# A change to a kernel

A Trainium2 kernel in raw Bass. Each change is traced through the code before it is run; then its result is given, and at the end why.

## The kernel

This version passes the check below. Parts that the changes do not touch are left out, as marked.

~~~python
import numpy as np
import concourse.bass as bass
from concourse import mybir
ALU = mybir.AluOpType
ACT = mybir.ActivationFunctionType
AX_X = mybir.AxisListType.X
F32 = mybir.dt.float32
F32R = mybir.dt.float32r
I32 = mybir.dt.int32
P = 128
D = 512
KT = D // P
EDGES = 2048
ET = EDGES // P
EQ = 4
HEADS = 8
DH = D // HEADS
PAIRS = HEADS // 2
PW = 2 * (DH + 1)
E0 = 8
F0 = 1024
TOP0 = max(P * 2 // E0, 1)
EG = P // TOP0
GROUPS = E0 // EG
CHUNKS0 = F0 // D
# ... lines 26 to 28 left out
NE = E1 + 1
CHUNK = [(0, 512), (512, 512), (1024, F1 - 1024)]
NC = len(CHUNK)
FT = -(-F1 // P)
JOIN = 3
JOINED = NE // JOIN * JOIN - (NE % JOIN == 0) * JOIN
assert NE - JOINED == 2
ALONE = JOIN
CARRY = [F1 * j // P * P for j in range(1, JOIN)]
CARRY = [0] + [F1 * j - c for j, c in zip(range(1, JOIN), CARRY)] + [0]
TILES = [(F1 + CARRY[j]) // P for j in range(JOIN - 1)] + [-(-(F1 + CARRY[JOIN - 1]) // P), FT]
LAST_ROWS = [P] * (JOIN - 1) + [F1 + CARRY[JOIN - 1] - (TILES[JOIN - 1] - 1) * P, F1 - (FT - 1) * P]
H_COLS = max(FT * P, F1 + max(CARRY))
DOWN = [[(0, 3), (3, 3), (6, 3), (9, n - 9)] for n in TILES]
HT_CHUNK = [[(0, 4), (4, 4), (8, n - 8)] for n in TILES]
W3_UNITS = len(DOWN[0])
UNITS = 2 * KT + W3_UNITS
SLOTS = 5
SMALL = (3 * ET, 2 * KT, 4, KT * E0, KT * E1, E1)
SETS = 2 * GROUPS * CHUNKS0
PAIRS_N = 6
SLOT = 3 * D
LN_EPS = 1e-5
ATT_EPS = 1e-6
LEAK = 0.01
TINY = 1e-37
def even(n):
    return n + n % 2
def up32(n):
    return -(-n // 32) * 32
def gps_kernel(nc, x, small_in, gcn_w, mlp_w, mlp_b, wq0, wk0, wv0, w1_0, b1_0, w2_0, b2_0,
# ... lines 60 to 65 left out
    def slot_at(i):
        return base + size_set * i
    def place(name, shape, dt, at):
        return nc.alloc_sbuf_tensor_at(name, shape, dt, offset=at)
    class Cursor:
        def __init__(self, at):
            self.at = at
        def __call__(self, name, shape, dt=F32):
            t = place(name, shape, dt, self.at)
            self.at += up32(int(np.prod(shape[1:])) * 4)
            return t
    w_set = [place(f"w_set{i}", [P, KT, EG, D], F32, slot_at(i)) for i in range(SLOTS)]
# ... lines 78 to 92 left out
    wk1_sb = c("wk1_sb", [P, KT, D])
# ... lines 94 to 96 left out
    wout_sb = c("wout_sb", [P, KT, D])
# ... lines 98 to 110 left out
    x1 = d("x1", [P, D])
    at_x2 = d.at
    x2 = d("x2", [P, D])
    x3 = x0
    xn = d("xn", [P, D])
    xnT = d("xnT", [P, KT, P])
    at_xT = d.at
    xT_hi = d("xT_hi", [P, KT, P], F32R)
    xT_lo = d("xT_lo", [P, KT, P], F32R)
# ... lines 120 to 123 left out
    ident = d("ident", [P, P])
# ... lines 125 to 128 left out
    group_rows = d("group_rows", [E0, GROUPS, P])
# ... lines 130 to 134 left out
    def part(i):
        return small_sb[:, sum(SMALL[:i]):sum(SMALL[:i + 1])]
# ... lines 137 to 144 left out
    dst_f = d("dst_f", [P, ET])
    ew_hi = d("ew_hi", [P, ET], F32R)
    ew_lo = d("ew_lo", [P, ET], F32R)
    stats = d("stats", [P, 6])
    mean_var = d("mean_var", [P, 2])
    var_eps = d("var_eps", [P, 1])
    rstd = d("rstd", [P, 1])
# ... lines 152 to 162 left out
    b2_rows = place("b2_rows", [E0, D], F32, at_rank)
# ... lines 164 to 178 left out
    mixT = gcnT
# ... lines 180 to 187 left out
    scatter = [f(f"scatter{g}", [P, P]) for g in range(GROUPS)]
    exT = [f(f"exT{g}", [P, KT, P]) for g in range(GROUPS)]
    mid = f("mid", [P, D])
    midT = [f(f"midT{r}", [P, KT, P]) for r in range(CHUNKS0)]
    unit_out = f("unit_out", [P, D])
    assert max(d.at, e.at, f.at) <= nc.sbuf_usable_end, (d.at, e.at)
    ps = nc.alloc_psum_tensor("ps", [P, 8, 512], F32)
    def bank(i):
        return ps[:, i, :]
    def tiles(i):
        return ps[:, i, :].rearrange("p (t n) -> p t n", t=KT)
    def row_of(i):
        return ps[:, i:i + NC, :].rearrange("p b n -> p (b n)")[:, 0:F1]
    def poly_bank(k):
        return bank(6 - k % 2)[:, 3 * P:4 * P]
    def sem(name):
        return nc.alloc_semaphore(name)
# ... lines 205 to 209 left out
    ld_set = [[sem(f"ld_set{i}_{t}") for t in range(KT)] for i in range(SLOTS)]
# ... lines 211 to 217 left out
    xn_ready, xnT_ps, xnT_ready = sem("xn_ready"), sem("xnT_ps"), sem("xnT_ready")
# ... lines 219 to 221 left out
    q_ps, k_ps, v_ps = sem("q_ps"), sem("k_ps"), sem("v_ps")
# ... lines 223 to 231 left out
    tok_ready, hot_gate_ready, gather_ps, exT_ready = sem("tok_ready"), sem("hot_gate_ready"), sem("gather_ps"), sem("exT_ready")
    gateT_ps, scatter_ready = sem("gateT_ps"), sem("scatter_ready")
    mid_ready, midT_ps, midT_ready = sem("mid_ready"), sem("midT_ps"), sem("midT_ready")
    ffn_used, unit_ready, ffn0_ps, x2_ready = sem("ffn_used"), sem("unit_ready"), sem("ffn0_ps"), sem("x2_ready")
    gnn1_ps, mixT_ps, mixT_ready, wout_ps = sem("gnn1_ps"), sem("mixT_ps"), sem("mixT_ready"), sem("wout_ps")
    x_hi_ready, x_lo_ready = sem("x_hi_ready"), sem("x_lo_ready")
    gate1_ps, negmax1_ready, exp1_ready, weights_ready = sem("gate1_ps"), sem("negmax1_ready"), sem("exp1_ready"), sem("weights_ready")
# ... lines 239 to 242 left out
    N_CONSTS = 7
    RANK_STEPS = 4
    def row(v):
        return v.rearrange("(a n) -> a n", a=1)
    def set_no(g, r, w):
        return 2 * CHUNKS0 * g + CHUNKS0 * w + r
    def loads_of(n):
        return 16 * (n // SLOTS + 1)
    def used_of(n, t):
        return KT * n + t + 1
    def kind_of(e):
        return e % JOIN if e < JOINED else ALONE
    def unit_w1(e, k):
        return k if isinstance(e, int) and e == 0 else UNITS * e - KT + k
    def unit_w2(e, k):
        if isinstance(e, int) and e in (0, NE - 1):
            return unit_w1(e, KT + k)
        return UNITS * e - KT + 2 * KT + k
    def unit_w3(e, u):
        if isinstance(e, int) and e >= NE - 2:
            return UNITS * (NE - 1) - KT + KT * (e - NE + 4) + u
        return UNITS * e + UNITS + u
    def pair_of_w1(e, k):
        return (k if isinstance(e, int) and e == 0 else k - KT) % PAIRS_N
    def pair_of_w2(e, k):
        if isinstance(e, int) and e in (0, NE - 1):
            return pair_of_w1(e, KT + k)
        return (k + KT) % PAIRS_N
    def pair_of_w3(e, u):
        if isinstance(e, int) and e >= NE - 2:
            return (KT * (e - NE + 3) + u) % PAIRS_N
        return u % PAIRS_N
    block = nc.Block()
    with block as blk:
        @blk.sync
        def _(sp):
# ... lines 279 to 286 left out
            def load_set(g, r, w, t):
                slot = set_no(g, r, w) % SLOTS
                source = (w1_0, w2_0)[w]
                sp.dma_start(w_set[slot][:, t], source[g, r, :, t]).then_inc(ld_set[slot][t], 16)
# ... lines 291 to 316 left out
            for t, (to, w, landed) in enumerate(((wk1_sb, wk1, ld_k), (wq1_sb, wq1, ld_q), (wv1_sb, wv1, ld_v),
                                                 (gnn_w_sb, gnn_w, ld_gnn_w))):
                sp.wait_ge(ffn_used, used_of(set_no(0, 1, 1), t))
                sp.dma_start(to[:], w).then_inc(landed, 16)
            sp.wait_ge(ffn_used, used_of(set_no(1, 0, 0), 0))
            sp.dma_start(wout_sb[:], wout).then_inc(ld_wout, 16)
            def load_up(raw, landed, w, k):
                sp.dma_start(raw[k][:], w[P * k:P * k + P, :]).then_inc(landed[k], 16)
            def load_down(e, u, kind):
                t0, n = DOWN[kind][u]
                w = w3[bass.ds(e, 1)].rearrange("a p t n -> (a p) t n")
                sp.dma_start(w3_raw[u][:, 0:n], w[:, t0:t0 + n]).then_inc(ld_down[u], 16)
            def one(w, i):
                return w[bass.ds(i, 1)].rearrange("a r n -> (a r) n")
            def next_w1(e):
                for k in range(KT):
                    sp.wait_ge(lo_ready, unit_w1(e - 1, k) + 1)
                    load_up(w1_raw, ld_up[0], one(w1, e - 1), k)
            def next_w2(e):
                for k in range(KT):
                    sp.wait_ge(lo_ready, unit_w2(e - 1, k) + 1)
                    load_up(w2_raw, ld_up[1], one(w2, e - 1), k)
            def next_w3(e, kind):
                for u in range(W3_UNITS):
                    sp.wait_ge(lo_ready, unit_w3(e - 1, u) + 1)
                    load_down(e, u, kind)
            sp.wait_ge(ffn_used, used_of(SETS - 1, KT - 1))
            sp.dma_start(gnn_b_all[:], row(gnn_b).to_broadcast([P, D])).then_inc(ld_l1_rows, 16)
            sp.dma_start(bout_all[:], row(bout).to_broadcast([P, D])).then_inc(ld_l1_rows, 16)
            for k in range(KT):
# ... lines 347 to 374 left out
        def _(pool):
            pg = nc.gpsimd
            n = [0]
            def then(ins):
                n[0] += 1
                ins.then_inc(pool_seq, 1)
                pool.wait_ge(pool_seq, n[0])
# ... lines 382 to 395 left out
            pg.affine_select(out=v, in_=v, compare_op=ALU.not_equal, fill=1.0, base=0,
                             pattern=[[-1, E0], [0, TOP0]], channel_multiplier=1).then_inc(consts, 1)
            def rsqrt_var(l):
                pool.wait_ge(var_ready, l + 1)
                pg.tensor_tensor(rstd[:], var_eps[:], neg_half[:], ALU.pow).then_inc(rstd_ready, 1)
            pool.wait_ge(consts, 2)
            rsqrt_var(0)
            pool.wait_ge(deg_ready, 1)
            pg.tensor_tensor(deg[:, 1:2], deg[:, 0:1], neg_half[:], ALU.pow).then_inc(dinv_ready, 1)
            rsqrt_var(1)
            rsqrt_var(2)
            def clear_pads(pairs):
                for i in pairs:
                    pg.memset(s_hi[i][:, F1:even(F1)].bitcast(F32), 0.0).then_inc(pads, 1)
                    pg.memset(s_lo[i][:, F1:even(F1)].bitcast(F32), 0.0).then_inc(pads, 1)
            pool.wait_ge(ffn0_ps, GROUPS)
            clear_pads(range(4))
            pool.wait_ge(q_ps, 2)
            clear_pads(range(4, 5))
            pool.wait_ge(y_ps, 2)
            clear_pads(range(5, PAIRS_N))
            rsqrt_var(3)
        @blk.scalar
        def _(act):
# ... lines 420 to 422 left out
            for r in range(CHUNKS0):
                act.dma_start(b1_rows[r][:], b1_0[:, D * r:D * r + D]).then_inc(ld_b, 16)
            act.dma_start(b2_rows[:], b2_0).then_inc(ld_b, 16)
            def copy_xnT(l, i):
                act.wait_ge(xnT_ps, l + 1)
                a.copy(xnT[:], tiles(i)).then_inc(xnT_ready, 1)
            def exp_q(l):
                act.wait_ge(negq_ready, l + 1)
                a.activation(neg_q[:], neg_q[:], ACT.Exp).then_inc(expq_ready, 1)
            def exp_k(l):
                act.wait_ge(negk_ready, l + 1)
                a.activation(neg_k[:], neg_k[:], ACT.Exp).then_inc(expk_ready, 1)
            def copy_v(l):
                act.wait_ge(v_ps, l + 1)
                v_in = bank(4).rearrange("p (h v) -> p h v", h=HEADS)
                if l == 0:
                    a.copy(v_aug[:, :, 0:DH], v_in).then_inc(v_ready, 1)
                else:
                    act.wait_ge(rstd_ready, 3)
                    a.activation(v_aug[:, :, 0:DH], v_in, ACT.Copy, scale=rstd[:]).then_inc(v_ready, 1)
            def copy_ah(i):
                act.wait_ge(ah_ps, i + 1)
                a.copy(ahT[:], tiles(1)).then_inc(ah_ready, 1)
            def leaked(layer):
                act.wait_ge(mlp_ps, layer + 1)
                a.mul(leak[:], bank(0), LEAK).then_inc(leak_ready, 1)
            copy_xnT(0, 0)
            act.wait_ge(y_ps, 1)
            a.copy(y[:], bank(1)).then_inc(y_ready, 1)
            exp_k(0)
            exp_q(0)
# ... lines 454 to 461 left out
            for g in range(GROUPS):
                for r in range(CHUNKS0):
                    act.wait_ge(ffn_used, used_of(set_no(g, r, 0), KT - 1))
                    if CHUNKS0 * g + r > 0:
                        act.wait_ge(midT_ps, CHUNKS0 * g + r)
                    a.activation(mid[:], bank(3 + CHUNKS0 * g + r), ACT.Gelu).then_inc(mid_ready, 1)
                act.wait_ge(ffn_used, used_of(set_no(g, 1, 1), KT - 1))
                a.copy(unit_out[:], bank(2)).then_inc(unit_ready, 1)
            act.wait_ge(xn_ready, 3)
            a.copy(x2[:], bank(7)).then_inc(x2_ready, 1)
            def hi_up(g, pair, raw, landed, e):
                act.wait_ge(landed, 16 * (e + 1))
                if not (isinstance(g, int) and g < PAIRS_N):
                    act.wait_ge(used, g - PAIRS_N + 1)
                a.copy(s_hi[pair][:, 0:F1], raw[:]).then_inc(hi_ready, 1)
            def hi_w1(e, k):
                hi_up(unit_w1(e, k), pair_of_w1(e, k), w1_raw[k], ld_up[0][k], e)
            def hi_w2(e, k):
                hi_up(unit_w2(e, k), pair_of_w2(e, k), w2_raw[k], ld_up[1][k], e)
            def hi_w3(e, u, kind):
                n = DOWN[kind][u][1]
                act.wait_ge(ld_down[u], 16 * (e + 1))
                act.wait_ge(used, unit_w3(e, u) - PAIRS_N + 1)
                a.copy(s_hi[pair_of_w3(e, u)][:, 0:n * D], w3_raw[u][:, 0:n].rearrange("p t n -> p (t n)")).then_inc(hi_ready, 1)
            def silu(e):
                act.wait_ge(used, unit_w1(e, KT - 1) + 1)
                if not (isinstance(e, int) and e == 0):
                    act.wait_ge(h_ready, e)
                else:
                    act.wait_ge(rstd_ready, 4)
                a.activation(act_a[:], row_of(0), ACT.Silu, scale=rstd[:]).then_inc(act_ready, 1)
            def hT_to_hi(e, c, kind):
                act.wait_ge(hT_ps, NC * e + c + 1)
                t0, n = HT_CHUNK[kind][c]
                a.copy(hT_hi[:, t0:t0 + n], tiles(NC + c)[:, 0:n]).then_inc(hT_hi_ready, 1)
            copy_xnT(2, 0)
            exp_k(1)
            copy_v(1)
            exp_q(1)
# ... lines 501 to 504 left out
            act.wait_ge(q_ps, 2)
            act.wait_ge(k_ps, 2)
            hi_w2(0, 0)
            act.wait_ge(v_ps, 2)
            act.wait_ge(y_ps, 2)
            hi_w2(0, 1)
            act.wait_ge(xnT_ps, 4)
            a.copy(xT_hi[:], tiles(4)).then_inc(x_hi_ready, 1)
            hi_w2(0, 2)
            hi_w2(0, 3)
            act.wait_ge(negmax1_ready, 1)
# ... lines 516 to 560 left out
        def _(dve):
            v = nc.vector
            n_seq = [0]
            def then(ins):
                n_seq[0] += 1
                ins.then_inc(seq, 1)
                dve.wait_ge(seq, n_seq[0])
            def variance(x_in):
                then(v.bn_stats(stats[:], x_in))
                then(v.bn_aggr(mean_var[:], stats[:]))
                v.tensor_scalar(var_eps[:], mean_var[:, 1:2], LN_EPS, None, ALU.add).then_inc(var_ready, 1)
            def normalise(l, x_in):
                dve.wait_ge(rstd_ready, l + 1)
                v.tensor_scalar(xn[:], x_in, mean_var[:, 0:1], rstd[:], ALU.subtract, ALU.mult).then_inc(xn_ready, 1)
            def layernorm(l, x_in):
                variance(x_in)
                normalise(l, x_in)
            def centre(l, x_in):
                then(v.bn_stats(stats[:], x_in))
                then(v.bn_aggr(mean_var[:], stats[:]))
                v.tensor_scalar(xn[:], x_in, mean_var[:, 0:1], None, ALU.subtract).then_inc(xn_ready, 1)
                v.tensor_scalar(var_eps[:], mean_var[:, 1:2], LN_EPS, None, ALU.add).then_inc(var_ready, 1)
            def scale_xT():
                dve.wait_ge(scale_ps, 1)
                dve.wait_ge(xnT_ready, 3)
                v.tensor_tensor(xsT[:], xnT[:], bank(5)[:, 0:P].unsqueeze(1).to_broadcast([P, KT, P]),
                                ALU.mult).then_inc(xsT_ready, 1)
            def scaled_keys():
                dve.wait_ge(k_ps, 2)
                dve.wait_ge(rstd_ready, 3)
                v.tensor_scalar(neg_k[:], bank(3), rstd[:], 0.0, ALU.mult, ALU.min).then_inc(negk_ready, 1)
                then(v.tensor_scalar(k_phi[:], bank(3), rstd[:], 0.0, ALU.mult, ALU.max))
                dve.wait_ge(expk_ready, 2)
                v.tensor_tensor(k_phi[:], k_phi[:], neg_k[:], ALU.add).then_inc(kphi_ready, 1)
            def negative(ready, i, neg, done):
                dve.wait_ge(*ready)
                v.tensor_scalar(neg[:], bank(i), 0.0, None, ALU.min).then_inc(done, 1)
            def phi(z, ready, i, neg, done):
                dve.wait_ge(*ready)
                v.scalar_tensor_tensor(z, bank(i), 0.0, neg[:], ALU.max, ALU.add).then_inc(done, 1)
            def negative_q(l):
                negative((q_ps, l + 1), 2, neg_q, negq_ready)
            def phi_q(l):
                phi(q_phi[:].rearrange("p a n -> p (a n)"), (expq_ready, l + 1), 2, neg_q, qphi_ready)
            def negative_k(l):
                negative((k_ps, l + 1), 3, neg_k, negk_ready)
            def phi_k(l):
                phi(k_phi[:], (expk_ready, l + 1), 3, neg_k, kphi_ready)
            def keep_diagonal(l):
                dve.wait_ge(kv_ps, l + 1)
                kv = ps[:, 5:7, 0:2 * PW].rearrange("p b (i c) -> p b i c", i=2)
                own = kv_diag[:].rearrange("p (b i) c -> p b i c", i=2)
                for half in range(2):
                    rows, cols = slice(DH * half, DH * half + DH), slice(PW // 2 * half, PW // 2 * half + PW // 2)
                    last = v.tensor_copy(own[rows, :, :, cols], kv[rows, :, :, cols])
                last.then_inc(kv_ready, 1)
            def attended(l):
                dve.wait_ge(att_ps, l + 1)
                o = ps[:, 3:5, 0:2 * PW].rearrange("p b (h c) -> p b h c", h=HEADS // 2)
                r = recip[:].rearrange("p (b h) -> p b h", b=2)
                then(v.tensor_scalar(r, o[:, :, :, DH], ATT_EPS, None, ALU.add))
                then(v.reciprocal(recip[:], recip[:]))
                v.tensor_tensor(mix[:].rearrange("p (b h c) -> p b h c", b=2, c=DH), o[:, :, :, 0:DH],
                                r.unsqueeze(3).to_broadcast([P, 2, HEADS // 2, DH]), ALU.mult).then_inc(mix_ready, 1)
            def leaky(layer):
                dve.wait_ge(leak_ready, layer + 1)
                v.tensor_tensor(gnn[:], bank(0), leak[:], ALU.max).then_inc(gnn_ready, 1)
            def gcn_bias(layer):
                dve.wait_ge(gcn_ps, layer + 1)
                v.tensor_tensor(gcnT[:], tiles(7), gcn_bT_sb[:, layer].unsqueeze(2).to_broadcast([P, KT, P]),
                                ALU.add).then_inc(gcn_ready, 1)
            def lo_up(g, pair, raw):
                dve.wait_ge(hi_ready, g + 1)
                v.tensor_tensor(s_lo[pair][:, 0:F1], raw[:], s_hi[pair][:, 0:F1].bitcast(F32), ALU.subtract).then_inc(lo_ready, 1)
            def lo_w1(e, k):
                lo_up(unit_w1(e, k), pair_of_w1(e, k), w1_raw[k])
            def lo_w2(e, k):
                lo_up(unit_w2(e, k), pair_of_w2(e, k), w2_raw[k])
            def lo_w3(e, u, kind):
                n = DOWN[kind][u][1] * D
                dve.wait_ge(hi_ready, unit_w3(e, u) + 1)
                pair = pair_of_w3(e, u)
                v.tensor_tensor(s_lo[pair][:, 0:n], w3_raw[u][:, 0:n // D].rearrange("p t n -> p (t n)"),
                                s_hi[pair][:, 0:n].bitcast(F32), ALU.subtract).then_inc(lo_ready, 1)
            def fill_attention():
                v.memset(kv_diag[:], 0.0)
                v.memset(v_aug[:, :, DH:DH + 1], 1.0)
# ... lines 648 to 659 left out
                def of_edge(t):
                    return t[:, EQ * q:EQ * q + EQ].bitcast(F32).unsqueeze(2).to_broadcast([P, EQ, P])
# ... lines 662 to 682 left out
            def power(k):
                dve.wait_ge(poly_ps, k)
                v.tensor_copy(poly_a[:, k], poly_bank(k)).then_inc(poly_ready, 1)
                dve.wait_ge(poly_ready, k + 1)
                then(v.scalar_tensor_tensor(polyT[:], poly_a[:, k], diff_w[:, k:k + 1], polyT[:], ALU.mult, ALU.add))
# ... lines 688 to 720 left out
            def choose(g):
# ... lines 722 to 728 left out
                v.tensor_tensor(hot_tok[g][:], iota[:, 0:TOP0].unsqueeze(1).to_broadcast([P, EG, TOP0]),
                                rank0[g][:].unsqueeze(2).to_broadcast([P, EG, TOP0]), ALU.is_equal).then_inc(tok_ready, 1)
                dve.wait_ge(tok_ready, g + 1)
                v.tensor_tensor(hot_gate[g][:], hot_tok[g][:], own.unsqueeze(2).to_broadcast([P, EG, TOP0]),
                                ALU.mult).then_inc(hot_gate_ready, 1)
            def copy_exT(g):
                dve.wait_ge(gather_ps, g + 1)
                v.tensor_copy(exT[g][:], tiles(1)).then_inc(exT_ready, 1)
            def copy_scatter(g):
                dve.wait_ge(gateT_ps, g + 1)
                v.tensor_copy(scatter[g][:], bank(1)[:, 0:P]).then_inc(scatter_ready, 1)
            def copy_midT(g, r):
                dve.wait_ge(midT_ps, CHUNKS0 * g + r + 1)
                v.tensor_copy(midT[r][:], tiles(0)).then_inc(midT_ready, 1)
            choose(0)
            copy_exT(0)
# ... lines 745 to 749 left out
            copy_scatter(1)
            copy_midT(1, 0)
            copy_midT(1, 1)
            dve.wait_ge(ffn0_ps, GROUPS)
            centre(2, bank(7))
            fill_attention()
            scale_xT()
            scaled_keys()
            dve.wait_ge(x2_ready, 1)
            dve.wait_ge(ld_l1_rows, 32)
            v.tensor_tensor(x1[:], x2[:], bout_all[:], ALU.add)
            keep_diagonal(1)
# ... lines 762 to 764 left out
            dve.wait_ge(y_ps, 2)
            v.scalar_tensor_tensor(y[:], bank(1), rstd[:], gnn_b_all[:], ALU.mult, ALU.add).then_inc(y_ready, 1)
            dve.wait_ge(mixT_ps, 1)
            v.tensor_copy(mixT[:], tiles(0)).then_inc(mixT_ready, 1)
            dve.wait_ge(gnn1_ps, 1)
            then(v.scalar_tensor_tensor(x1[:], bank(7), 0.0, x1[:], ALU.max, ALU.add))
            lo_w1(0, 0)
            lo_w1(0, 1)
            dve.wait_ge(wout_ps, 1)
            then(v.tensor_tensor(x3[:], bank(2), x1[:], ALU.add))
            centre(3, x3[:])
            v.memset(h[:, F1:even(H_COLS)], 0.0)
            lo_w1(0, 2)
            dve.wait_ge(x_hi_ready, 1)
            v.tensor_tensor(xT_lo[:], tiles(4), xT_hi[:].bitcast(F32), ALU.subtract).then_inc(x_lo_ready, 1)
            lo_w1(0, 3)
            dve.wait_ge(xnT_ps, 4)
            v.tensor_copy(xnT[:], tiles(4)).then_inc(xnT_ready, 1)
            def gated(e, kind, carries):
                dve.wait_ge(act_ready, e + 1)
                dve.wait_ge(used, unit_w2(e, KT - 1) + 1)
                if not (isinstance(e, int) and e == 0):
                    dve.wait_ge(hT_ps, NC * e)
                at = CARRY[kind]
                if at:
                    left = TILES[kind - 1] * P
                    v.tensor_copy(h[:, 0:at], h[:, left:left + at]).then_inc(carry_ready, 1)
                    dve.wait_ge(carry_ready, carries)
                v.scalar_tensor_tensor(h[:, at:at + F1], act_a[:], weights1[:, bass.ds(e, 1)], row_of(NC),
                                       ALU.mult, ALU.mult).then_inc(h_ready, 1)
            def hT_to_lo(e, c, kind):
                dve.wait_ge(hT_hi_ready, NC * e + c + 1)
                t0, n = HT_CHUNK[kind][c]
                v.tensor_tensor(hT_lo[:, t0:t0 + n], tiles(NC + c)[:, 0:n], hT_hi[:, t0:t0 + n].bitcast(F32),
                                ALU.subtract).then_inc(hT_lo_ready, 1)
            def router_max():
                dve.wait_ge(gate1_ps, 1)
                dve.wait_ge(rstd_ready, 4)
                v.tensor_copy(weights1[:, 0:1], rstd[:])
                then(v.scalar_tensor_tensor(logits1[:], bank(7)[:, 0:E1], rstd[:], gate1_b, ALU.mult, ALU.add))
                then(v.reduce_max(small[:, 2:3], logits1[:], AX_X))
                v.tensor_scalar(small[:, 0:1], small[:, 2:3], -1.0, None, ALU.mult).then_inc(negmax1_ready, 1)
# ... lines 807 to 839 left out
            def carries_by(e):
                return e // JOIN * (JOIN - 1) + e % JOIN
# ... lines 842 to 866 left out
            dve.wait_ge(used, unit_w3(last, W3_UNITS - 1) + 1)
            v.tensor_tensor(xn[:], bank(6), x3[:], ALU.add).then_inc(out_ready, 1)
        @blk.tensor
        def _(pe):
            t_ = nc.tensor
            mm = t_.matmul
            def transpose_x(l, i):
                pe.wait_ge(xn_ready, l + 1)
                for k in range(KT):
                    last = t_.transpose(tiles(i)[:, k], xn[:, P * k:P * k + P], ident[:])
                last.then_inc(xnT_ps, 1)
            def project_q(w, rows, ms=range(KT)):
                for m in ms:
                    for k in range(KT):
                        last = mm(tiles(2)[:, m], w[:, k, P * m:P * m + P], rows[:, k], start=(k == 0), stop=(k == KT - 1))
                if KT - 1 in ms:
                    last.then_inc(q_ps, 1)
            def project_kv(i, done, w, ks=range(KT)):
                for k in ks:
                    last = mm(bank(i), xnT[:, k], w[:, k], start=(k == 0), stop=(k == KT - 1))
                if KT - 1 in ks:
                    last.then_inc(done, 1)
            def keys_values(l):
                pe.wait_ge(kphi_ready, l + 1)
                pe.wait_ge(v_ready, l + 1)
                for p in range(PAIRS):
                    last = mm(ps[:, 5 + p // 2, PW * (p % 2):PW * (p % 2) + PW], k_phi[:, P * p:P * p + P],
                              v_aug[:, 2 * p:2 * p + 2].rearrange("p h c -> p (h c)"), start=True, stop=True)
                last.then_inc(kv_ps, 1)
            def attend(l):
                pe.wait_ge(kv_ready, l + 1)
                pe.wait_ge(qphi_ready, l + 1)
                for p in range(PAIRS):
                    last = mm(ps[:, 3 + p // 2, PW * (p % 2):PW * (p % 2) + PW], q_phi[:, p], kv_diag[:, p], start=True, stop=True)
                last.then_inc(att_ps, 1)
            def neighbours(rows, i, done):
                for k in range(KT):
                    last = mm(tiles(i)[:, k], rows[:, P * k:P * k + P], adjT[:], start=True, stop=True)
                last.then_inc(done, 1)
            def count_edges(q):
                pe.wait_ge(hot_ready, q + 1)
                for t in range(EQ):
                    last = mm(bank(7)[:, 0:3 * P], hot_src[q % 2][:, t], hot_dst[q % 2][:, t].rearrange("p a n -> p (a n)"),
                              start=(q == 0 and t == 0), stop=(q == ET // EQ - 1 and t == EQ - 1))
                last.then_inc(hot_used, 1)
            def power(k):
                pe.wait_ge(poly_ready, k)
                if k == 1:
                    last = t_.transpose(poly_bank(1), poly_a[:, 0], ident[:])
                else:
                    last = mm(poly_bank(k), poly_a[:, 0], poly_a[:, k - 1], start=True, stop=True)
                last.then_inc(poly_ps, 1)
            def gcn_product():
                pe.wait_ge(ld_gcn[1], 16)
                pe.wait_ge(ah_ready, 1)
                pe.wait_ge(gcn_ready, 1)
                for m in range(KT):
                    for k in range(KT):
                        last = mm(tiles(7)[:, m], gcn1_sb[:, k, P * m:P * m + P], ahT[:, k], start=(k == 0), stop=(k == KT - 1))
                last.then_inc(gcn_ps, 1)
            def mlp_bias(layer):
                mm(bank(0), ones[0:1, :], mlp_b_row[:, layer], start=True, stop=False)
            def mlp_product(layer):
                pe.wait_ge(ld_mlp[layer], 16)
                pe.wait_ge(gcn_ready, layer + 1)
                for k in range(KT):
                    last = mm(bank(0), gcnT[:, k], mlp_w_sb[layer][:, k], start=False, stop=(k == KT - 1))
                last.then_inc(mlp_ps, 1)
            def bias1(g, r):
                mm(bank(3 + CHUNKS0 * g + r), group_rows[:, g], b1_rows[r][:], start=True, stop=True)
            def bias2(g):
                mm(bank(2), group_rows[:, g], b2_rows[:], start=True, stop=True)
            def keep_warm(steps, i):
                for _ in range(steps):
                    mm(tiles(i), ident[:], ones[:].unsqueeze(1).to_broadcast([P, KT, P]), start=True, stop=True)
            pe.wait_ge(consts, 4)
            keep_warm(2, 7)
            transpose_x(0, 0)
            pe.wait_ge(xnT_ready, 1)
            pe.wait_ge(ld_k, 16)
            project_kv(3, k_ps, wk0_sb, range(2))
# ... lines 948 to 996 left out
            def gather(g):
                pe.wait_ge(tok_ready, g + 1)
                for k in range(KT):
                    last = mm(tiles(1)[:, k], xn[:, P * k:P * k + P], hot_tok[g][:].rearrange("p j t -> p (j t)"),
                              start=True, stop=True)
                last.then_inc(gather_ps, 1)
            def transpose_gate(g):
                pe.wait_ge(hot_gate_ready, g + 1)
                pe.wait_ge(exT_ready, g + 1)
                t_.transpose(bank(1)[:, 0:P], hot_gate[g][:].rearrange("p j t -> p (j t)"), ident[:]).then_inc(gateT_ps, 1)
            def ffn_up(g, r, t):
                n = set_no(g, r, 0)
                pe.wait_ge(ld_set[n % SLOTS][t], loads_of(n))
                for j in range(EG):
                    own = slice(TOP0 * j, TOP0 * j + TOP0)
                    last = mm(bank(3 + CHUNKS0 * g + r)[own], exT[g][:, t, own], w_set[n % SLOTS][:, t, j], start=False, stop=True,
                              skip_group_check=True)
                last.then_inc(ffn_used, 1)
            def transpose_mid(g, r):
                pe.wait_ge(mid_ready, CHUNKS0 * g + r + 1)
                if CHUNKS0 * g + r > 0:
                    pe.wait_ge(midT_ready, CHUNKS0 * g + r)
                for k in range(KT):
                    last = t_.transpose(tiles(0)[:, k], mid[:, P * k:P * k + P], ident[:])
                last.then_inc(midT_ps, 1)
            def ffn_down(g, r, t):
                n = set_no(g, r, 1)
                pe.wait_ge(ld_set[n % SLOTS][t], loads_of(n))
                for j in range(EG):
                    own = slice(TOP0 * j, TOP0 * j + TOP0)
                    last = mm(bank(2)[own], midT[r][:, t, own], w_set[n % SLOTS][:, t, j], start=False, stop=True,
                              skip_group_check=True)
                last.then_inc(ffn_used, 1)
            def scatter_out(g):
                pe.wait_ge(unit_ready, g + 1)
                pe.wait_ge(scatter_ready, g + 1)
                mm(bank(7), scatter[g][:], unit_out[:], start=False, stop=True, skip_group_check=True).then_inc(ffn0_ps, 1)
            pe.wait_ge(probs_ready, 1)
            for e in range(E0):
                last = t_.transpose(ps[:, 5 + e // KT, P * (e % KT):P * (e % KT) + P],
                                    probs0[:, e:e + 1].to_broadcast([P, P]), ident[:])
            last.then_inc(probs_bc, 1)
            keep_warm(2, 7)
            mm(bank(7), ident[:], x1[:], start=True, stop=True)
            gather(0)
            pe.wait_ge(exT_ready, 1)
            for t in range(KT):
# ... lines 1044 to 1047 left out
            transpose_mid(0, 0)
            pe.wait_ge(scatter_ready, 1)
            gather(1)
            pe.wait_ge(midT_ready, 1)
# ... lines 1052 to 1062 left out
            for t in range(KT):
                ffn_up(1, 0, t)
            pe.wait_ge(scatter_ready, 2)
            for t in range(KT):
                ffn_up(1, 1, t)
            transpose_mid(1, 0)
            pe.wait_ge(midT_ready, 3)
            for t in range(KT):
                ffn_down(1, 0, t)
            transpose_mid(1, 1)
            keep_warm(1, 1)
            pe.wait_ge(midT_ready, 4)
            for t in range(KT - 1):
                ffn_down(1, 1, t)
                keep_warm(1, 1)
            ffn_down(1, 1, KT - 1)
            scatter_out(1)
            keep_warm(2, 1)
            transpose_x(2, 0)
            pe.wait_ge(rstd_ready, 3)
            t_.transpose(bank(5)[:, 0:P], rstd[:].to_broadcast([P, P]), ident[:]).then_inc(scale_ps, 1)
            pe.wait_ge(xnT_ready, 3)
            pe.wait_ge(ld_k, 32)
            project_kv(3, k_ps, wk1_sb)
            pe.wait_ge(ld_v, 32)
            project_kv(4, v_ps, wv1_sb)
            pe.wait_ge(ld_q, 32)
            pe.wait_ge(xsT_ready, 1)
            project_q(wq1_sb, xsT, range(KT // 2))
# ... lines 1092 to 1102 left out
            pe.wait_ge(y_ready, 2)
            mm(bank(7), polyT[:], y[:], start=True, stop=True).then_inc(gnn1_ps, 1)
            pe.wait_ge(ld_wout, 16)
            pe.wait_ge(mixT_ready, 1)
            for k in range(KT):
                last = mm(bank(2), mixT[:, k], wout_sb[:, k], start=(k == 0), stop=(k == KT - 1))
            last.then_inc(wout_ps, 1)
            keep_warm(2, 1)
            transpose_x(3, 4)
            def up(g, pair, i, k):
                pe.wait_ge(lo_ready, g + 1)
                hi, lo = s_hi[pair], s_lo[pair]
                for c0, n in CHUNK:
                    for w in (hi, lo):
                        mm(bank(i + c0 // D)[:, 0:even(n)], xT_hi[:, k], w[:, c0:c0 + even(n)], start=(k == 0 and w is hi), stop=False)
                if isinstance(g, int) and g == 0:
                    pe.wait_ge(x_lo_ready, 1)
                for c0, n in CHUNK:
                    last = mm(bank(i + c0 // D)[:, 0:even(n)], xT_lo[:, k], hi[:, c0:c0 + even(n)], start=False, stop=(k == KT - 1))
                last.then_inc(used, 1)
            def up_w1(e, k):
                if k == 0 and not (isinstance(e, int) and e == 0):
                    pe.wait_ge(act_ready, e)
                up(unit_w1(e, k), pair_of_w1(e, k), 0, k)
            def up_w2(e, k):
                if k == 0 and not (isinstance(e, int) and e == 0):
                    pe.wait_ge(hT_lo_ready, NC * e)
                up(unit_w2(e, k), pair_of_w2(e, k), NC, k)
            def transpose_h(e, c, kind):
                pe.wait_ge(h_ready, e + 1)
                t0, n = HT_CHUNK[kind][c]
                for t in range(n):
                    last = t_.transpose(tiles(NC + c)[:, t], h[:, P * (t0 + t):P * (t0 + t) + P], ident[:])
                last.then_inc(hT_ps, 1)
# ... lines 1137 to 1150 left out
            pe.wait_ge(pads, 2 * PAIRS_N)
            pe.wait_ge(x_hi_ready, 1)
            for k in range(KT):
                up_w1(0, k)
                if k == 1:
                    pe.wait_ge(xnT_ready, 4)
                    for j in range(KT):
                        last = mm(bank(7)[:, 0:E1], xnT[:, j], gate1_w[:, j], start=(j == 0), stop=(j == KT - 1))
                    last.then_inc(gate1_ps, 1)
            for k in range(KT):
                up_w2(0, k)
            def body(e, kind):
                up_w1(e, 0)
                up_w1(e, 1)
                transpose_h(e - 1, 0, kind)
                up_w1(e, 2)
                transpose_h(e - 1, 1, kind)
                up_w1(e, 3)
                transpose_h(e - 1, 2, kind)
                for u in range(W3_UNITS):
                    down(e - 1, u, kind)
                for k in range(KT):
                    up_w2(e, k)
# ... lines 1174 to 1198 left out
def by_tile(w):
    return np.ascontiguousarray(w.reshape(-1, P, w.shape[-1]).transpose(1, 0, 2))
def down_rows(ws):
    full = np.zeros((NE, FT * P, D), ws[0].dtype)
    for e0 in range(0, JOINED, JOIN):
        rows = np.concatenate(ws[e0:e0 + JOIN])
        first = 0
        for j in range(JOIN):
            own = rows[first:first + TILES[j] * P]
            full[e0 + j, :len(own)] = own
            first += TILES[j] * P
    for e in range(JOINED, NE):
        full[e, :F1] = ws[e]
    return full.reshape(NE, FT, P, D).swapaxes(1, 2)
def laid_out(i):
# ... lines 1214 to 1218 left out
    small += [i["L0_gnn_b_gcn"].reshape(2 * KT, P).T, np.tile(i["L1_gnn_diffusion_weights"], (P, 1))]
    small += [by_tile(i[k]).reshape(P, -1) for k in ("L0_ffn_Wg", "L1_ffn_gate_w")]
    small += [np.tile(i["L1_ffn_routing_bias"], (P, 1))]
# ... lines 1222 to 1234 left out
def kernel(**inputs):
# ... lines 1236 to 1239 left out
    for name, laid in laid_out({k: np.asarray(v) for k, v in inputs.items()}).items():
        a = np.ascontiguousarray(laid)
        arrays[f"in_{name}"] = a
        args.append(nc.dram_tensor(f"in_{name}", a.shape, mybir.dt.from_np(a.dtype), kind="ExternalInput").ap())
    args.append(nc.dram_tensor("out_x", (P, D), F32, kind="ExternalOutput").ap())
# ... lines 1245 to 1248 left out
~~~

## The check

Each version is built for the chip and then run in the instruction-level simulator with its race detector on. The run must end, and the outputs must be finite and agree with the reference within bounds. A version can fail by a data race, a semaphore race, a deadlock, NaN or inf, wrong values, a read of memory that it has not written, or a refusal by the build. The simulator fills memory that was never written with NaN and refuses most reads of bytes that still belong to an earlier tile.

## Change 1, to the kernel above

~~~diff
--- before.py
+++ after.py
@@ -52,6 +52,8 @@
 ATT_EPS = 1e-6
 LEAK = 0.01
 TINY = 1e-37
+HALF = [slice(0, D // 2), slice(D // 2, D)]
+HALF_T = [slice(0, KT // 2), slice(KT // 2, KT)]
 def even(n):
     return n + n % 2
 def up32(n):
@@ -145,7 +147,7 @@
     dst_f = d("dst_f", [P, ET])
     ew_hi = d("ew_hi", [P, ET], F32R)
     ew_lo = d("ew_lo", [P, ET], F32R)
-    stats = d("stats", [P, 6])
+    stats = d("stats", [P, 12])
     mean_var = d("mean_var", [P, 2])
     var_eps = d("var_eps", [P, 1])
     rstd = d("rstd", [P, 1])
@@ -198,6 +200,15 @@
         return ps[:, i, :].rearrange("p (t n) -> p t n", t=KT)
     def row_of(i):
         return ps[:, i:i + NC, :].rearrange("p b n -> p (b n)")[:, 0:F1]
+    def half_tiles(i, b):
+        return ps[:, i + b, HALF[0]].rearrange("p (t n) -> p t n", t=KT // 2)
+    def half_bank(i):
+        return ps[:, i, HALF[0]]
+    x2_ps = [half_bank(4), half_bank(7)]
+    unit_1_ps = [half_bank(2), half_bank(3)]
+    wout_halves = [half_bank(2), half_bank(6)]
+    def both_halves(i):
+        return ps[:, i:i + 2, HALF[0]].rearrange("p b (t n) -> p b t n", t=KT // 2)
     def poly_bank(k):
         return bank(6 - k % 2)[:, 3 * P:4 * P]
     def sem(name):
@@ -232,7 +243,7 @@
     tok_ready, hot_gate_ready, gather_ps, exT_ready = sem("tok_ready"), sem("hot_gate_ready"), sem("gather_ps"), sem("exT_ready")
     gateT_ps, scatter_ready = sem("gateT_ps"), sem("scatter_ready")
     mid_ready, midT_ps, midT_ready = sem("mid_ready"), sem("midT_ps"), sem("midT_ready")
-    ffn_used, unit_ready, ffn0_ps, x2_ready = sem("ffn_used"), sem("unit_ready"), sem("ffn0_ps"), sem("x2_ready")
+    ffn_used, unit_ps, unit_ready, ffn0_ps, x2_ready = (sem(n) for n in ("ffn_used", "unit_ps", "unit_ready", "ffn0_ps", "x2_ready"))
     gnn1_ps, mixT_ps, mixT_ready, wout_ps = sem("gnn1_ps"), sem("mixT_ps"), sem("mixT_ready"), sem("wout_ps")
     x_hi_ready, x_lo_ready = sem("x_hi_ready"), sem("x_lo_ready")
     gate1_ps, negmax1_ready, exp1_ready, weights_ready = sem("gate1_ps"), sem("negmax1_ready"), sem("exp1_ready"), sem("weights_ready")
@@ -340,7 +351,7 @@
                 for u in range(W3_UNITS):
                     sp.wait_ge(lo_ready, unit_w3(e - 1, u) + 1)
                     load_down(e, u, kind)
-            sp.wait_ge(ffn_used, used_of(SETS - 1, KT - 1))
+            sp.wait_ge(unit_ps, 2)
             sp.dma_start(gnn_b_all[:], row(gnn_b).to_broadcast([P, D])).then_inc(ld_l1_rows, 16)
             sp.dma_start(bout_all[:], row(bout).to_broadcast([P, D])).then_inc(ld_l1_rows, 16)
             for k in range(KT):
@@ -408,7 +419,7 @@
                 for i in pairs:
                     pg.memset(s_hi[i][:, F1:even(F1)].bitcast(F32), 0.0).then_inc(pads, 1)
                     pg.memset(s_lo[i][:, F1:even(F1)].bitcast(F32), 0.0).then_inc(pads, 1)
-            pool.wait_ge(ffn0_ps, GROUPS)
+            pool.wait_ge(ffn0_ps, 2)
             clear_pads(range(4))
             pool.wait_ge(q_ps, 2)
             clear_pads(range(4, 5))
@@ -465,10 +476,18 @@
                     if CHUNKS0 * g + r > 0:
                         act.wait_ge(midT_ps, CHUNKS0 * g + r)
                     a.activation(mid[:], bank(3 + CHUNKS0 * g + r), ACT.Gelu).then_inc(mid_ready, 1)
-                act.wait_ge(ffn_used, used_of(set_no(g, 1, 1), KT - 1))
-                a.copy(unit_out[:], bank(2)).then_inc(unit_ready, 1)
-            act.wait_ge(xn_ready, 3)
-            a.copy(x2[:], bank(7)).then_inc(x2_ready, 1)
+                if g == 0:
+                    act.wait_ge(ffn_used, used_of(set_no(g, 1, 1), KT - 1))
+                    a.copy(unit_out[:], bank(2)).then_inc(unit_ready, 1)
+            for b in range(2):
+                act.wait_ge(unit_ps, b + 1)
+                a.copy(unit_out[:, HALF[b]], unit_1_ps[b]).then_inc(unit_ready, 1)
+            for b in range(2):
+                act.wait_ge(xnT_ps, 3 + b)
+                a.copy(xnT[:, HALF_T[b]], half_tiles(0, b)).then_inc(xnT_ready, 1)
+            act.wait_ge(xn_ready, 4)
+            for b in range(2):
+                a.copy(x2[:, HALF[b]], x2_ps[b]).then_inc(x2_ready, 1)
             def hi_up(g, pair, raw, landed, e):
                 act.wait_ge(landed, 16 * (e + 1))
                 if not (isinstance(g, int) and g < PAIRS_N):
@@ -494,7 +513,6 @@
                 act.wait_ge(hT_ps, NC * e + c + 1)
                 t0, n = HT_CHUNK[kind][c]
                 a.copy(hT_hi[:, t0:t0 + n], tiles(NC + c)[:, 0:n]).then_inc(hT_hi_ready, 1)
-            copy_xnT(2, 0)
             exp_k(1)
             copy_v(1)
             exp_q(1)
@@ -508,8 +526,9 @@
             act.wait_ge(v_ps, 2)
             act.wait_ge(y_ps, 2)
             hi_w2(0, 1)
-            act.wait_ge(xnT_ps, 4)
-            a.copy(xT_hi[:], tiles(4)).then_inc(x_hi_ready, 1)
+            for b in range(2):
+                act.wait_ge(xnT_ps, 5 + b)
+                a.copy(xT_hi[:, HALF_T[b]], half_tiles(4, b)).then_inc(x_hi_ready, 1)
             hi_w2(0, 2)
             hi_w2(0, 3)
             act.wait_ge(negmax1_ready, 1)
@@ -566,8 +585,8 @@
                 ins.then_inc(seq, 1)
                 dve.wait_ge(seq, n_seq[0])
             def variance(x_in):
-                then(v.bn_stats(stats[:], x_in))
-                then(v.bn_aggr(mean_var[:], stats[:]))
+                then(v.bn_stats(stats[:, 0:6], x_in))
+                then(v.bn_aggr(mean_var[:], stats[:, 0:6]))
                 v.tensor_scalar(var_eps[:], mean_var[:, 1:2], LN_EPS, None, ALU.add).then_inc(var_ready, 1)
             def normalise(l, x_in):
                 dve.wait_ge(rstd_ready, l + 1)
@@ -575,14 +594,16 @@
             def layernorm(l, x_in):
                 variance(x_in)
                 normalise(l, x_in)
-            def centre(l, x_in):
-                then(v.bn_stats(stats[:], x_in))
+            def half_stats(x_in, b):
+                then(v.bn_stats(stats[:, 6 * b:6 * b + 6], x_in))
+            def centre(x_in):
                 then(v.bn_aggr(mean_var[:], stats[:]))
-                v.tensor_scalar(xn[:], x_in, mean_var[:, 0:1], None, ALU.subtract).then_inc(xn_ready, 1)
+                for b in range(2):
+                    v.tensor_scalar(xn[:, HALF[b]], x_in[b], mean_var[:, 0:1], None, ALU.subtract).then_inc(xn_ready, 1)
                 v.tensor_scalar(var_eps[:], mean_var[:, 1:2], LN_EPS, None, ALU.add).then_inc(var_ready, 1)
             def scale_xT():
                 dve.wait_ge(scale_ps, 1)
-                dve.wait_ge(xnT_ready, 3)
+                dve.wait_ge(xnT_ready, 4)
                 v.tensor_tensor(xsT[:], xnT[:], bank(5)[:, 0:P].unsqueeze(1).to_broadcast([P, KT, P]),
                                 ALU.mult).then_inc(xsT_ready, 1)
             def scaled_keys():
@@ -750,12 +771,14 @@
             copy_scatter(1)
             copy_midT(1, 0)
             copy_midT(1, 1)
-            dve.wait_ge(ffn0_ps, GROUPS)
-            centre(2, bank(7))
+            for b in range(2):
+                dve.wait_ge(ffn0_ps, b + 1)
+                half_stats(x2_ps[b], b)
+            centre(x2_ps)
             fill_attention()
             scale_xT()
             scaled_keys()
-            dve.wait_ge(x2_ready, 1)
+            dve.wait_ge(x2_ready, 2)
             dve.wait_ge(ld_l1_rows, 32)
             v.tensor_tensor(x1[:], x2[:], bout_all[:], ALU.add)
             keep_diagonal(1)
@@ -770,16 +793,20 @@
             then(v.scalar_tensor_tensor(x1[:], bank(7), 0.0, x1[:], ALU.max, ALU.add))
             lo_w1(0, 0)
             lo_w1(0, 1)
-            dve.wait_ge(wout_ps, 1)
-            then(v.tensor_tensor(x3[:], bank(2), x1[:], ALU.add))
-            centre(3, x3[:])
+            for b in range(2):
+                dve.wait_ge(wout_ps, b + 1)
+                then(v.tensor_tensor(x3[:, HALF[b]], wout_halves[b], x1[:, HALF[b]], ALU.add))
+                half_stats(x3[:, HALF[b]], b)
+            centre([x3[:, half] for half in HALF])
             v.memset(h[:, F1:even(H_COLS)], 0.0)
             lo_w1(0, 2)
-            dve.wait_ge(x_hi_ready, 1)
-            v.tensor_tensor(xT_lo[:], tiles(4), xT_hi[:].bitcast(F32), ALU.subtract).then_inc(x_lo_ready, 1)
+            for b in range(2):
+                dve.wait_ge(x_hi_ready, b + 1)
+                v.tensor_tensor(xT_lo[:, HALF_T[b]], half_tiles(4, b), xT_hi[:, HALF_T[b]].bitcast(F32),
+                                ALU.subtract).then_inc(x_lo_ready, 1)
             lo_w1(0, 3)
-            dve.wait_ge(xnT_ps, 4)
-            v.tensor_copy(xnT[:], tiles(4)).then_inc(xnT_ready, 1)
+            dve.wait_ge(xnT_ps, 6)
+            v.tensor_copy(xnT[:].rearrange("p (b t) n -> p b t n", b=2), both_halves(4)).then_inc(xnT_ready, 1)
             def gated(e, kind, carries):
                 dve.wait_ge(act_ready, e + 1)
                 dve.wait_ge(used, unit_w2(e, KT - 1) + 1)
@@ -875,6 +902,13 @@
                 for k in range(KT):
                     last = t_.transpose(tiles(i)[:, k], xn[:, P * k:P * k + P], ident[:])
                 last.then_inc(xnT_ps, 1)
+            def transpose_halves(l, i):
+                for b in range(2):
+                    pe.wait_ge(xn_ready, 2 * l - 1 + b)
+                    for k in range(KT // 2):
+                        at = P * (KT // 2 * b + k)
+                        last = t_.transpose(half_tiles(i, b)[:, k], xn[:, at:at + P], ident[:])
+                    last.then_inc(xnT_ps, 1)
             def project_q(w, rows, ms=range(KT)):
                 for m in ms:
                     for k in range(KT):
@@ -935,7 +969,11 @@
             def bias1(g, r):
                 mm(bank(3 + CHUNKS0 * g + r), group_rows[:, g], b1_rows[r][:], start=True, stop=True)
             def bias2(g):
-                mm(bank(2), group_rows[:, g], b2_rows[:], start=True, stop=True)
+                if g == 0:
+                    mm(bank(2), group_rows[:, g], b2_rows[:], start=True, stop=True)
+                    return
+                for b in range(2):
+                    mm(unit_1_ps[b], group_rows[:, g], b2_rows[:, HALF[b]], start=True, stop=True)
             def keep_warm(steps, i):
                 for _ in range(steps):
                     mm(tiles(i), ident[:], ones[:].unsqueeze(1).to_broadcast([P, KT, P]), start=True, stop=True)
@@ -1027,17 +1065,34 @@
                     last = mm(bank(2)[own], midT[r][:, t, own], w_set[n % SLOTS][:, t, j], start=False, stop=True,
                               skip_group_check=True)
                 last.then_inc(ffn_used, 1)
+            def ffn_down_halves(r, t):
+                n = set_no(1, r, 1)
+                final = r == CHUNKS0 - 1 and t == KT - 1
+                pe.wait_ge(ld_set[n % SLOTS][t], loads_of(n))
+                for b in range(2):
+                    for j in range(EG):
+                        own = slice(TOP0 * j, TOP0 * j + TOP0)
+                        last = mm(unit_1_ps[b][own], midT[r][:, t, own], w_set[n % SLOTS][:, t, j, HALF[b]], start=False, stop=True,
+                                  skip_group_check=True)
+                    if final:
+                        last.then_inc(unit_ps, 1)
+                if not final:
+                    last.then_inc(ffn_used, 1)
             def scatter_out(g):
-                pe.wait_ge(unit_ready, g + 1)
                 pe.wait_ge(scatter_ready, g + 1)
-                mm(bank(7), scatter[g][:], unit_out[:], start=False, stop=True, skip_group_check=True).then_inc(ffn0_ps, 1)
+                for b in range(2):
+                    if g == 0:
+                        mm(x2_ps[b], ident[:], x1[:, HALF[b]], start=True, stop=True)
+                    pe.wait_ge(unit_ready, 1 if g == 0 else 2 + b)
+                    last = mm(x2_ps[b], scatter[g][:], unit_out[:, HALF[b]], start=False, stop=True, skip_group_check=True)
+                    if g == 1:
+                        last.then_inc(ffn0_ps, 1)
             pe.wait_ge(probs_ready, 1)
             for e in range(E0):
                 last = t_.transpose(ps[:, 5 + e // KT, P * (e % KT):P * (e % KT) + P],
                                     probs0[:, e:e + 1].to_broadcast([P, P]), ident[:])
             last.then_inc(probs_bc, 1)
             keep_warm(2, 7)
-            mm(bank(7), ident[:], x1[:], start=True, stop=True)
             gather(0)
             pe.wait_ge(exT_ready, 1)
             for t in range(KT):
@@ -1068,23 +1123,25 @@
             transpose_mid(1, 0)
             pe.wait_ge(midT_ready, 3)
             for t in range(KT):
-                ffn_down(1, 0, t)
+                ffn_down_halves(0, t)
             transpose_mid(1, 1)
             keep_warm(1, 1)
             pe.wait_ge(midT_ready, 4)
             for t in range(KT - 1):
-                ffn_down(1, 1, t)
+                ffn_down_halves(1, t)
                 keep_warm(1, 1)
-            ffn_down(1, 1, KT - 1)
+            ffn_down_halves(1, KT - 1)
             scatter_out(1)
             keep_warm(2, 1)
-            transpose_x(2, 0)
+            transpose_halves(2, 0)
             pe.wait_ge(rstd_ready, 3)
             t_.transpose(bank(5)[:, 0:P], rstd[:].to_broadcast([P, P]), ident[:]).then_inc(scale_ps, 1)
-            pe.wait_ge(xnT_ready, 3)
             pe.wait_ge(ld_k, 32)
-            project_kv(3, k_ps, wk1_sb)
+            for b in range(2):
+                pe.wait_ge(xnT_ready, 3 + b)
+                project_kv(3, k_ps, wk1_sb, range(2 * b, 2 * b + 2))
             pe.wait_ge(ld_v, 32)
+            pe.wait_ge(x2_ready, 2)
             project_kv(4, v_ps, wv1_sb)
             pe.wait_ge(ld_q, 32)
             pe.wait_ge(xsT_ready, 1)
@@ -1104,19 +1161,22 @@
             mm(bank(7), polyT[:], y[:], start=True, stop=True).then_inc(gnn1_ps, 1)
             pe.wait_ge(ld_wout, 16)
             pe.wait_ge(mixT_ready, 1)
-            for k in range(KT):
-                last = mm(bank(2), mixT[:, k], wout_sb[:, k], start=(k == 0), stop=(k == KT - 1))
-            last.then_inc(wout_ps, 1)
+            for b in range(2):
+                for k in range(KT):
+                    last = mm(wout_halves[b], mixT[:, k], wout_sb[:, k, HALF[b]], start=(k == 0), stop=(k == KT - 1))
+                last.then_inc(wout_ps, 1)
             keep_warm(2, 1)
-            transpose_x(3, 4)
+            transpose_halves(3, 4)
             def up(g, pair, i, k):
                 pe.wait_ge(lo_ready, g + 1)
+                if isinstance(g, int) and g == 2:
+                    pe.wait_ge(x_hi_ready, 2)
                 hi, lo = s_hi[pair], s_lo[pair]
                 for c0, n in CHUNK:
                     for w in (hi, lo):
                         mm(bank(i + c0 // D)[:, 0:even(n)], xT_hi[:, k], w[:, c0:c0 + even(n)], start=(k == 0 and w is hi), stop=False)
-                if isinstance(g, int) and g == 0:
-                    pe.wait_ge(x_lo_ready, 1)
+                if isinstance(g, int) and g in (0, 2):
+                    pe.wait_ge(x_lo_ready, g // 2 + 1)
                 for c0, n in CHUNK:
                     last = mm(bank(i + c0 // D)[:, 0:even(n)], xT_lo[:, k], hi[:, c0:c0 + even(n)], start=False, stop=(k == KT - 1))
                 last.then_inc(used, 1)
@@ -1153,7 +1213,7 @@
             for k in range(KT):
                 up_w1(0, k)
                 if k == 1:
-                    pe.wait_ge(xnT_ready, 4)
+                    pe.wait_ge(xnT_ready, 5)
                     for j in range(KT):
                         last = mm(bank(7)[:, 0:E1], xnT[:, j], gate1_w[:, j], start=(j == 0), stop=(j == KT - 1))
                     last.then_inc(gate1_ps, 1)
~~~

### Trace

1. Hunks in order.
 - Adds `HALF` (0:256, 256:512) and `HALF_T` (0:2, 2:4).
 - `stats` grows from 6 to 12 columns.
 - New views: `half_tiles(i,b)` in banks i+b, `x2_ps` in banks 4/7, `unit_1_ps` in 2/3, `wout_halves` in 2/6, `both_halves`.
 - New semaphore `unit_ps`. SP waits on it in place of `ffn_used` 32. Pool waits for `ffn0_ps` 2.
 - ACT: halved copies of `unit_out`, `xnT`, `x2`, `xT_hi`; `copy_xnT(2, 0)` removed.
 - DVE: `half_stats`, a `centre` over two halves, `xnT_ready` 4, `x2_ready` 2, halved `x3` and `xT_lo`, and an `xnT` copy from two banks.
 - PE: `transpose_halves`, split `bias2(1)`, `ffn_down_halves`, `scatter_out` in halves with the x1 seed moved into it, `project_kv` in two calls, halved wout, new waits in `up`, `xnT_ready` 5.

2. Constants: TOP0 = 32, EG = 4, GROUPS = 2, CHUNKS0 = 2, SETS = 8. The `stats` tile grows from 32 to 64 padded bytes, which is small. Its 12 columns are two six-value records. `half_stats` writes 0:6 and 6:12, each through `then`, before `bn_aggr(mean_var[:], stats[:])`. Both halves have 256 elements, and `variance` still passes 0:6, so it reads nothing unwritten.

3. Does anyone still expect `ffn_used` 32? `ffn_down_halves` increments it for set 6 (t = 0..3, values 25 to 28) and set 7 (t = 0..2, values 29 to 31). The final call increments `unit_ps` twice instead. The printed waits: ACT Gelu for g=1 needs 20 and 24; ACT's set wait for g=0 needs 16; SP's late waits are at most 17; the former 32 is now `sp.wait_ge(unit_ps, 2)`. The second `unit_ps` increment sits on the last matmul, and the Trainium skill (TensorE page) says matmuls complete in program order, so the set slots are free. The unseen SP lines cannot be checked.

4. Bank 4 now holds half of x2. Is Gelu (0,1) on ACT still reading it when `mm(x2_ps[b], ident[:], x1[:, HALF[b]], start=True, ...)` runs, before the `unit_ready` wait? The call of `scatter_out(0)` is left out. It consumes the group's down product, and `transpose_mid(0, 1)` waits for `mid_ready` 2, which follows that Gelu. If it follows that product on the PE queue, the seed follows the Gelu read. The x1 bytes are next written by DVE after `x2_ready` 2, far behind this read.

5. Accumulation bits: the seed starts bank 4 columns 0:256 over all four quadrants, then `scatter[0]` adds. Bank 7 goes likewise. In between, the printed group 1 work uses banks 5, 6, 2, 3, 0, 1, and printed `keep_warm` calls use bank 1. No printed start=True lands in 4 or 7 before `scatter_out(1)` adds. Left-out lines 1052-1062 are not guessed at.

6. `bias2(1)` starts banks 2 and 3. Bank 3's last reader is Gelu (0,0), earlier on ACT than the `unit_ready` 1 copy that frees bank 2. Any order that protects bank 2 protects bank 3. Then `w_set[...][:, t, j, HALF[b]]` is a legal [128,256] operand, and outputs start at partitions 0/32/64/96. Each bank's down matmuls find the bias bits set and add.

7. Final down call: b=0 ends with `unit_ps` 1 and ACT copies bank 2 while PE writes bank 3, a different bank. Then `unit_ps` 2 and bank 3 is copied. `unit_ready` goes 1, 2, 3, and `scatter_out(1)` waits 2 + b. Overwriting `unit_out` is safe if `scatter_out(0)` comes earlier on PE, as the counts of `unit_ready` demand.

8. DVE waits `ffn0_ps` 1, reads bank 4 while PE writes bank 7, then waits 2. `centre` increments `xn_ready` to 3 and 4. Could ACT read bank 4 beside DVE? ACT's x2 copies wait for `xn_ready` 4, and DVE's remaining centre instruction touches only SBUF. No bank is shared.

9. `transpose_halves(2, 0)`: waits 2·2−1+b = 3, 4; writes banks 0 and 1; `xnT_ps` becomes 3, 4. Old readers: DVE midT copy of bank 0 (`midT_ready` 4 waited) and the scatter copy of bank 1 (`scatter_ready` 2 waited). ACT copies after 3 + b and `xnT_ready` becomes 3, 4. PE takes columns 0,1 at 3 and 2,3 at 4; `start=(k == 0)` and `stop` fall once each across the two calls, and `k_ps` increments only in the second. `scale_xT` waits 4.

10. Reuse of banks 3 and 4: bank 3's ACT read finished with `unit_ready` 3, which PE waited on. For bank 4, `pe.wait_ge(x2_ready, 2)` precedes `project_kv(4, ...)`. Is there a cycle? ACT reaches the x2 copies after `xnT_ps` 4 and `xn_ready` 4, both earlier on PE and DVE, so there is none. Bank 7 is next rewritten after `y_ready` 2, and DVE passed `x2_ready` 2 before that.

11. Output projection: b=0 in bank 2, b=1 in bank 6, four matmuls each with its own start. Bank 6 was read by `keep_diagonal(1)`, whose `kv_ready` PE waits on in `attend`. A poly read there feeds polyT, needed before gnn1. DVE reads bank 2 at `wout_ps` 1 while PE writes bank 6. Each x3 half goes through `then` before its stats. `centre` brings `xn_ready` to 5, 6.

12. `transpose_halves(3, 4)`: waits 5, 6; banks 4 and 5; `xnT_ps` 5, 6. Bank 4's attended read and bank 5's scale and kv reads lie behind mixT/kv waits. ACT reads bank 4, then bank 5; DVE's xT_lo half b waits `x_hi_ready` b+1, so each trails ACT by one bank. The `xnT` copy reads both banks as matching [128,2,2,128] patterns after both ACT reads.

13. Does `up` meet unready halves? g=0,1 read columns 0,1: `x_hi_ready` 1 and `x_lo_ready` 1. g=2 waits 2 for each. Later g follow on PE. Could up_w2(0), which writes banks 3 to 5, meet readers of 4 and 5? PE waits `xnT_ready` 5 at k==1, set by DVE's last read of both banks. That copy needs `lo_w1(0, 3)`, which needs `hi_ready` 4 and no PE step past g=1, so no cycle forms.

14. Other WARs: xn for level 3 is rewritten after `scale_xT` saw `xnT_ready` 4, past both transposes. `var_eps` is rewritten after `rstd_ready` 3 was waited on. Pool's pads keep the same moment, since `ffn0_ps` 2 is now the very last scatter.

15. No fault is found in the printed lines. The riskiest new access is v's product into bank 4, whose x2 half ACT still copies; `pe.wait_ge(x2_ready, 2)` closes it. The remaining risk is in left-out lines using banks 3/4 or old counts. The forecast is a pass.

Verdict before the run: it passes the check (chance of passing: 87 in 100).

### Result

The version passed the check.

## Why change 1 passed

A near version failed with a data race:

~~~text
PsumBankConflict: PSUM bank conflict (core 0): Activation READ(ps) and the earlier PE WRITE(ps) both use PSUM bank 2, partitions 0-31, and nothing orders them: the earlier instruction is PE instruction #285 and engine Activation is only synchronized with PE instructions through #284.
Prior Instruction I-2261 :  PE Matmult out=[dt.float32@ps_set+1280:[[4096, 32], [1, 256]]] in=[dt.float32@w_set2_51_set+6400:[[8192, 128], [1, 256]], dt.float32@midT1_166_set+384:[[512, 128], [1, 32]]] start_tensor_calc=False stop_tensor_calc=True tile_size=(128, 32) tile_position=(0, 0) 
[cut]
~~~

From that version to this one (the hunks that bear on the fault; 3 others are left out):

~~~diff
--- before.py
+++ after.py
@@ -203,4 +203,9 @@
     def half_tiles(i, b):
         return ps[:, i + b, HALF[0]].rearrange("p (t n) -> p t n", t=KT // 2)
+    def half_bank(i):
+        return ps[:, i, HALF[0]]
+    x2_ps = [half_bank(4), half_bank(7)]
+    unit_1_ps = [half_bank(2), half_bank(3)]
+    wout_halves = [half_bank(2), half_bank(6)]
     def both_halves(i):
         return ps[:, i:i + 2, HALF[0]].rearrange("p b (t n) -> p b t n", t=KT // 2)
@@ -477,10 +482,11 @@
             for b in range(2):
                 act.wait_ge(unit_ps, b + 1)
-                a.copy(unit_out[:, HALF[b]], bank(2)[:, HALF[b]]).then_inc(unit_ready, 1)
+                a.copy(unit_out[:, HALF[b]], unit_1_ps[b]).then_inc(unit_ready, 1)
             for b in range(2):
                 act.wait_ge(xnT_ps, 3 + b)
                 a.copy(xnT[:, HALF_T[b]], half_tiles(0, b)).then_inc(xnT_ready, 1)
             act.wait_ge(xn_ready, 4)
-            a.copy(x2[:], bank(7)).then_inc(x2_ready, 1)
+            for b in range(2):
+                a.copy(x2[:, HALF[b]], x2_ps[b]).then_inc(x2_ready, 1)
             def hi_up(g, pair, raw, landed, e):
                 act.wait_ge(landed, 16 * (e + 1))
@@ -767,11 +773,11 @@
             copy_midT(1, 1)
             for b in range(2):
-                dve.wait_ge(ffn0_ps, GROUPS + b)
-                half_stats(bank(7), b)
-            centre(bank(7))
+                dve.wait_ge(ffn0_ps, b + 1)
+                half_stats(x2_ps[b], b)
+            centre(x2_ps)
             fill_attention()
             scale_xT()
             scaled_keys()
-            dve.wait_ge(x2_ready, 1)
+            dve.wait_ge(x2_ready, 2)
             dve.wait_ge(ld_l1_rows, 32)
             v.tensor_tensor(x1[:], x2[:], bout_all[:], ALU.add)
@@ -790,7 +796,7 @@
             for b in range(2):
                 dve.wait_ge(wout_ps, b + 1)
-                then(v.tensor_tensor(x3[:, HALF[b]], bank(2)[:, HALF[b]], x1[:, HALF[b]], ALU.add))
-                half_stats(x3, b)
-            centre(x3)
+                then(v.tensor_tensor(x3[:, HALF[b]], wout_halves[b], x1[:, HALF[b]], ALU.add))
+                half_stats(x3[:, HALF[b]], b)
+            centre([x3[:, half] for half in HALF])
             v.memset(h[:, F1:even(H_COLS)], 0.0)
             lo_w1(0, 2)
@@ -964,5 +970,9 @@
                 mm(bank(3 + CHUNKS0 * g + r), group_rows[:, g], b1_rows[r][:], start=True, stop=True)
             def bias2(g):
-                mm(bank(2), group_rows[:, g], b2_rows[:], start=True, stop=True)
+                if g == 0:
+                    mm(bank(2), group_rows[:, g], b2_rows[:], start=True, stop=True)
+                    return
+                for b in range(2):
+                    mm(unit_1_ps[b], group_rows[:, g], b2_rows[:, HALF[b]], start=True, stop=True)
             def keep_warm(steps, i):
                 for _ in range(steps):
@@ -1056,22 +1066,26 @@
                               skip_group_check=True)
                 last.then_inc(ffn_used, 1)
-            def last_tile():
-                n, t = set_no(1, 1, 1), KT - 1
+            def ffn_down_halves(r, t):
+                n = set_no(1, r, 1)
+                final = r == CHUNKS0 - 1 and t == KT - 1
                 pe.wait_ge(ld_set[n % SLOTS][t], loads_of(n))
                 for b in range(2):
                     for j in range(EG):
                         own = slice(TOP0 * j, TOP0 * j + TOP0)
-                        last = mm(bank(2)[own, HALF[b]], midT[1][:, t, own], w_set[n % SLOTS][:, t, j, HALF[b]], start=False, stop=True,
+                        last = mm(unit_1_ps[b][own], midT[r][:, t, own], w_set[n % SLOTS][:, t, j, HALF[b]], start=False, stop=True,
                                   skip_group_check=True)
-                    last.then_inc(unit_ps, 1)
-                pe.wait_ge(scatter_ready, 2)
+                    if final:
+                        last.then_inc(unit_ps, 1)
+                if not final:
+                    last.then_inc(ffn_used, 1)
+            def scatter_out(g):
+                pe.wait_ge(scatter_ready, g + 1)
                 for b in range(2):
-                    pe.wait_ge(unit_ready, 2 + b)
-                    last = mm(bank(7)[:, HALF[b]], scatter[1][:], unit_out[:, HALF[b]], start=False, stop=True, skip_group_check=True)
-                    last.then_inc(ffn0_ps, 1)
-            def scatter_out(g):
-                pe.wait_ge(unit_ready, g + 1)
-                pe.wait_ge(scatter_ready, g + 1)
-                mm(bank(7), scatter[g][:], unit_out[:], start=False, stop=True, skip_group_check=True).then_inc(ffn0_ps, 1)
+                    if g == 0:
+                        mm(x2_ps[b], ident[:], x1[:, HALF[b]], start=True, stop=True)
+                    pe.wait_ge(unit_ready, 1 if g == 0 else 2 + b)
+                    last = mm(x2_ps[b], scatter[g][:], unit_out[:, HALF[b]], start=False, stop=True, skip_group_check=True)
+                    if g == 1:
+                        last.then_inc(ffn0_ps, 1)
             pe.wait_ge(probs_ready, 1)
             for e in range(E0):
@@ -1111,12 +1124,13 @@
             pe.wait_ge(midT_ready, 3)
             for t in range(KT):
-                ffn_down(1, 0, t)
+                ffn_down_halves(0, t)
             transpose_mid(1, 1)
             keep_warm(1, 1)
             pe.wait_ge(midT_ready, 4)
             for t in range(KT - 1):
-                ffn_down(1, 1, t)
+                ffn_down_halves(1, t)
                 keep_warm(1, 1)
-            last_tile()
+            ffn_down_halves(1, KT - 1)
+            scatter_out(1)
             keep_warm(2, 1)
             transpose_halves(2, 0)
@@ -1128,4 +1142,5 @@
                 project_kv(3, k_ps, wk1_sb, range(2 * b, 2 * b + 2))
             pe.wait_ge(ld_v, 32)
+            pe.wait_ge(x2_ready, 2)
             project_kv(4, v_ps, wv1_sb)
             pe.wait_ge(ld_q, 32)
@@ -1149,5 +1164,5 @@
             for b in range(2):
                 for k in range(KT):
-                    last = mm(bank(2)[:, HALF[b]], mixT[:, k], wout_sb[:, k, HALF[b]], start=(k == 0), stop=(k == KT - 1))
+                    last = mm(wout_halves[b], mixT[:, k], wout_sb[:, k, HALF[b]], start=(k == 0), stop=(k == KT - 1))
                 last.then_inc(wout_ps, 1)
             keep_warm(2, 1)
~~~

The likeliest break is the hand-off of the last group 1 down product from PE to ACT. In `ffn_down_halves`, the b=0 matmuls end with `unit_ps` 1 and ACT starts its copy while PE issues the b=1 matmuls. `unit_1_ps = [half_bank(2), half_bank(3)]` puts those halves in different banks, so the read and the writes never share one.

The near version kept both halves in bank 2, as `bank(2)[own, HALF[b]]` and `bank(2)[:, HALF[b]]`. Its message names a PE write at `ps` element 1280 = 2·512 + 256. That is bank 2, column 256, the first b=1 matmul, with stationary offset 384, so t = 3. ACT was synchronized only through PE #284, which fits the `unit_ps` 1 increment, and the conflicting write is #285. The columns are disjoint, but the message counts by bank and partitions.

The rule comes from the message and from the Trainium skill's PSUM page: two engines on one bank and quadrant collide even at disjoint columns.

The same split covers DVE's early reads: `x2_ps` uses banks 4 and 7, `wout_halves` banks 2 and 6. Borrowing bank 4 is covered by `pe.wait_ge(x2_ready, 2)` before `project_kv(4, v_ps, wv1_sb)`. Those places were not reached by the near run's message; their failure is not run.

On a chip. No chip run of this version is shown, and a pass in the simulator leaves that open.

The trace in hindsight. The forecast was right. Step 7 decided it: after `unit_ps` 1, ACT reads bank 2 while PE writes bank 3. Steps 8 and 11 apply the same test to banks 4/7 and 2/6.



Steps 4, 5 and 6 rest partly on left-out lines: the calls of `scatter_out(0)` and `bias2(1)` and lines 1052-1062. Step 11 relies on the left-out call of `attend(1)`. The pass settles, for the simulator, the doubt about old readers of banks 3 and 4 and about left-out `ffn_used` counts. Step 15 ranked bank 4's v product as riskiest; the near run shows the `unit_ps` hand-off was the place that failed there.

To carry over. When a PSUM result is split so that one engine reads the first half while PE still writes the second, check that the halves lie in different banks or different quadrants, since disjoint columns of one bank still collide. Then check that each newly borrowed bank is drained before its next writer.
